# A change to a kernel

A Trainium2 kernel in raw Bass. Each change is traced through the code before it is run; then its result is given, and at the end why.

## The inputs

From the reference program:

~~~python
kernel_name = 'mk_early_fusion_d1_tok_img1024_r4_b84700'
~~~

The reference program's inputs, by name, type and shape:

~~~text
x: float32 [32, 3, 96, 96]
txt: float32 [32, 32, 256]
L0_tok_W: float32 [256, 768]
L0_tok_b: float32 [256]
L0_tok_class_token: float32 [1, 1, 256]
L0_tok_pos_embedding: float32 [1, 37, 256]
L0_attn_wq_lat: float32 [256, 64]
L0_attn_wk_lat: float32 [256, 64]
L0_attn_wv_lat: float32 [256, 64]
L0_attn_wq_heads: float32 [64, 256]
L0_attn_wk_heads: float32 [64, 256]
L0_attn_wv_heads: float32 [64, 256]
L0_attn_w_proj: float32 [256, 256]
L0_attn_b_proj: float32 [256]
L0_ffn_ln_g: float32 [256]
L0_ffn_ln_b: float32 [256]
L0_ffn_bn_g: float32 [256]
L0_ffn_bn_b: float32 [256]
L0_ffn_bn_mean: float32 [256]
L0_ffn_bn_var: float32 [256]
L0_ffn_Wr: float32 [256, 8]
L0_ffn_br: float32 [8]
L0_ffn_W_down: float32 [8, 256, 64]
L0_ffn_b_down: float32 [8, 64]
L0_ffn_W_up: float32 [8, 64, 256]
L0_ffn_b_up: float32 [8, 256]
~~~

## The kernel

This version passes the check below. Parts that the changes do not touch are left out, as marked.

~~~python
from contextlib import ExitStack
import numpy as np
import concourse.bass as bass
from concourse import mybir
ALU = mybir.AluOpType
ACT = mybir.ActivationFunctionType
F32 = mybir.dt.float32
BF16 = mybir.dt.bfloat16
I32 = mybir.dt.int32
U32 = mybir.dt.uint32
AX_X = mybir.AxisListType.X
ds = bass.ds
P = 128
B = 32
NPATCH, NTXT = 36, 32
T = 1 + NPATCH + NTXT
TP = T + 1
C = 256
KC = C // P
KX = 3 * 16 * 16 // P
RT = 4
NPT, NTT = NPATCH // RT, NTXT // RT
# ... lines 23 to 52 stand in the diff
        h0c = sb("h0c", [B, C])
        xT = sb("xT", [P, KC, B * TP])
# ... lines 55 to 61 stand in the diff
        wlqv = sb("wlqv", [P, KC, P])
        wlk = sb("wlk", [P, KC, P])
        whq = sb("whq", [LAT, C])
        whk = sb("whk", [LAT, C])
        whv = sb("whv", [P, C])
        latqv = sb("latqv", [P, GN])
        latk = sb("latk", [P, GN])
        wp = sb("wp", [P, KC, C])
        bp = sb("bp", [P, C])
        tokb = sb("tokb", [P, C])
# ... lines 72 to 81 left out
        wsel = sb("wsel", [P, G, WPK])
        hid = sb("hid", [HID + 1, G, T])
        xh = sb("xh", [P, 3, 2, C])
        xhc = sb("xhc", [B, C])
        st = sb("st", [P, 3, 2, 6])
        mv = sb("mv", [P, 3, 2, 2])
        sd = sb("sd", [P, 3, 2])
        rs = sb("rs", [P, 3, 2])
        ytile = sb("ytile", [P, 2, KC, P])
        h1 = sb("h1", [P, 2, C])
        zh = sb("zh", [P, 2, C])
        area = sb("area", [P, KX * C + 3 * KX * P + NPT * C])
# ... lines 94 to 107 stand in the diff
        ntop = sb("ntop", [B, 1])
        ex = sb("ex", [B, EXPERTS])
        exs = sb("exs", [B, 1])
        exr = sb("exr", [B, 1])
        pr = sb("pr", [B, EXPERTS])
        ptop = sb("ptop", [B, 8])
        pidx = sb("pidx", [B, 8], U32)
        gate_col = sb("gate_col", [B, P])
        idx_col = sb("idx_col", [B, 1])
        gate = sb("gate", [P, B])
        idx = sb("idx", [1, B], I32)
# ... lines 119 to 128 stand in the diff
        cls_dve, cls_sqrt, cls_x, bn_dve = sem("cls_dve"), sem("cls_sqrt"), sem("cls_x"), sem("bn_dve")
# ... lines 130 to 145 stand in the diff
            def load_patch(j, t):
                sp.dma_start(xin[:, t, :, :], patches[j, :, :, :]).then_inc(l_x[t], 16)
            load_patch(0, 0)
            sp.dma_start(wt[:, KX // 2:KX, :], wtok[:, KX // 2:KX, :]).then_inc(l_wt, 16)
            load_patch(1, 1)
            load_patch(2, 2)
            sp.dma_start(tokb[:, :], tok_b).then_inc(l_tokb, 16)
            sp.dma_start(posb, pos_rows).then_inc(l_pos, 16)
            for j in range(3, NPT):
                sp.wait_ge(patch_mm, j - 2)
                load_patch(j, j % 3)
            sp.dma_start(wall[:, :, :], experts).then_inc(l_wall, 16)
            with sp.Fori(0, NG) as i:
                sp.wait_ge(out_done, i * G + G)
                sp.dma_start(out[ds(i, 1), :, :].rearrange("o p n -> (o p) n"),
                             oT[:, ds(i, 1), :, :].rearrange("p o k n -> p (o k n)")).then_inc(stored, 16)
            sp.wait_ge(stored, 16 * NG)
        @block.gpsimd
        def _(pool):
            pool.memset(ident[:, :], 0.0).then_inc(consts, 1)
            pool.memset(ident_bf[:, :], 0.0).then_inc(consts, 1)
            pool.memset(head_of_row[:, :], 1.0).then_inc(consts, 1)
            pool.memset(seq_of_row[:, :], 1.0).then_inc(consts, 1)
# ... lines 169 to 175 stand in the diff
                pool.affine_select(out=m[:, :], in_=m[:, :], compare_op=ALU.is_ge, fill=0.0, base=0,
                                   pattern=[[-per, cnt]], channel_multiplier=1).then_inc(consts, 1)
                pool.wait_ge(consts, IDENTITIES + 1 + 2 * n)
                pool.affine_select(out=m[:, :], in_=m[:, :], compare_op=ALU.is_ge, fill=0.0, base=per - 1,
                                   pattern=[[per, cnt]], channel_multiplier=-1).then_inc(consts, 1)
            pad = xT[:, :, :].rearrange("p k (b t) -> p k b t", t=TP)[:, :, :, T:TP]
            pool.memset(pad, 0.0).then_inc(consts, 1)
            pool.wait_ge(l_pos, 16)
# ... lines 184 to 218 stand in the diff
                                 y4[:, :, :, ds(1 + j * RT, RT)]).then_inc(ytile_cp, 1)
            pool.wait_ge(yT_cp, B)
            gather_ytile(0, 0)
            gather_ytile(1, 1)
            with pool.Fori(1, NT // 2) as i:
                for t in range(2):
                    pool.wait_ge(proj_mm, i * 2 + t)
                    gather_ytile(i * 2 + t, t)
            pool.wait_ge(proj_mm, NT)
            gather_ytile(NT - 1, 0)
            pool.wait_ge(l_wall, 16)
            pool.wait_ge(r_dve, 11)
            def pick(b, t):
                e = pool.value_load(idx[0:1, ds(b, 1)], min_val=0, max_val=EXPERTS - 1)
                pool.tensor_copy(wsel[:, t:t + 1, :], wall[:, ds(e, 1), :]).then_inc(wsel_cp, 1)
            for t in range(G):
                pick(t, t)
            with pool.Fori(1, NG) as i:
                for t in range(G):
                    pool.wait_ge(up_mm, i * G + t - G + 1)
                    pick(i * G + t, t)
        @block.scalar
        def _(act):
            act.dma_start(wt[:, 0:KX // 2, :], wtok[:, 0:KX // 2, :]).then_inc(l_wt, 16)
            act.dma_start(h0c[:, :], cls_tok).then_inc(l_cls, 16)
            act.dma_start(xhc[:, :], pos_cls).then_inc(l_cls, 16)
            act.dma_start(colp[:, :, :], cols).then_inc(l_cols, 16)
# ... lines 246 to 252 stand in the diff
            act.dma_start(whk[:, :], w_heads_k).then_inc(l_wattn, 16)
            act.dma_start(whv[LAT:P, :], w_heads_v).then_inc(l_wattn, 16)
            act.dma_start(wp[:, :, :], w_proj).then_inc(l_wproj, 16)
            act.dma_start(bp[:, :], b_proj).then_inc(l_wproj, 16)
            x4 = xT[:, :, :].rearrange("p k (b t) -> p k b t", t=TP)
            act.wait_ge(consts, FILLED)
            act.wait_ge(bn_dve, 1)
            act.activation(bn_tmp[:, :], bn_scale[:, :], ACT.Sqrt).then_inc(cls_sqrt, 1)
            act.wait_ge(cls_dve, 3)
            act.activation(sd[0:B, 0, 0:1], mv[0:B, 0, 0, 1:2], ACT.Sqrt, bias=eps_col[0:B, :]).then_inc(cls_sqrt, 1)
            act.wait_ge(xpose_a, 1)
            act.copy(x4[:, :, :, 0:1].rearrange("p k b o -> p k (b o)"),
                     ps[:, 6, 0:KC * B].rearrange("p (k b) -> p k b", k=KC)).then_inc(xT_done, 1)
            def evac_tiles(j, t, with_txt=True):
                act.wait_ge(xpose_a, j + 2)
                for u, at in ((0, 1), (1, 1 + NPATCH)):
                    if u and not with_txt:
                        continue
                    last = act.copy(
                        x4[:, :, :, j * RT + at:(j + 1) * RT + at],
# ... lines 273 to 278 left out
            for j in range(NPT):
                deviations(j, j % 3)
                if j:
                    evac_tiles(j - 1, (j - 1) % 3)
            evac_tiles(NPT - 1, (NPT - 1) % 3, with_txt=False)
            def latqv_out(g, first=False):
                act.wait_ge(latqv_mm, g + 1)
                if not first:
                    act.wait_ge(q_mm, g)
# ... lines 288 to 328 stand in the diff
            r4 = h1T[:, :, :].rearrange("p k (b t) -> p k b t", t=TP)
            def deviation_c(n, s, rows):
                act.wait_ge(aggr_c, n + 1)
                act.activation(sd[0:rows, s, 0:1], mv[0:rows, s, 0, 1:2], ACT.Sqrt, bias=eps2_col[0:rows, :],
                               scale=1.0 + EPS).then_inc(sqrt_c, 1)
            def evac_c(n, s, at, cnt):
                act.wait_ge(xpose_c, n + 1)
                for k in range(KC):
                    act.activation(z4[:, k, :, ds(at, cnt)],
# ... lines 338 to 340 left out
                src = ps[:, 6 + s, 0:KC * B * cnt].rearrange("p (k b s) -> p k b s", k=KC, s=cnt)
                if cnt == 1:
                    act.copy(r4[:, :, :, 0], src[:, :, :, 0]).then_inc(h1T_cp, 1)
                else:
                    act.copy(r4[:, :, :, ds(at, cnt)], src).then_inc(h1T_cp, 1)
# ... lines 346 to 348 left out
            with act.Fori(0, (NT - 3) // 2) as i:
# ... lines 350 to 357 left out
            act.activation(ex[:, :], lg[:, :], ACT.Exp, bias=ntop[:, :], accum_out=exs[:, :]).then_inc(r_act, 1)
            act.wait_ge(hid_ones, 1)
            def relu(b, t, first=False):
                act.wait_ge(down_mm, b + 1)
                if not first:
                    act.wait_ge(up_mm, b - G + 1)
                act.activation(hid[0:HID, t, :], ps[0:HID, t % 2, 0:T], ACT.Relu,
                               bias=wsel[0:HID, t, WPK - 1:WPK]).then_inc(relu_done, 1)
            for t in range(G):
                relu(t, t, first=True)
            with act.Fori(1, NG) as i:
                for t in range(G):
                    relu(i * G + t, t)
        @block.tensor
        def _(pe):
            pe.wait_ge(consts, IDENTITIES)
            pe.wait_ge(cls_x, 1)
            for k in range(KC):
                last = nc.tensor.transpose(ps[:, 6, k * B:(k + 1) * B], xhc[:, k * P:(k + 1) * P],
                                           ident[0:B, 0:B])
            last.then_inc(xpose_a, 1)
            def products(j, t, turn, first=False):
# ... lines 380 to 382 left out
                for k in range(KX):
                    last = nc.tensor.matmul(ps[:, t, 0:C], xin[:, t, k, :], wt[:, k, :], start=(k == 0),
                                            stop=(k == KX - 1))
                last.then_inc(patch_mm, 1)
            def transposes(j, t, first=False, with_txt=True):
# ... lines 388 to 390 left out
                for u in range(2 if with_txt else 1):
                    for k in range(KC):
                        c = (2 * u + k) * P
                        last = nc.tensor.transpose(ps[:, 3 + t, c:c + P], xh[:, t, u, k * P:(k + 1) * P],
                                                   ident[:, :])
                last.then_inc(xpose_a, 1)
            pe.wait_ge(l_wt, 32)
            for j in range(NPT):
# ... lines 399 to 401 left out
            transposes(NPT - 1, (NPT - 1) % 3, with_txt=False)
            def latents(g, first=False):
                cols_ = ds(g * GN, GN)
# ... lines 405 to 416 left out
            def heads(g, first=False):
                pe.wait_ge(latqv_cp, g + 1)
                for u in range(2):
                    if not first:
                        pe.wait_ge((v_cpd, v_cpa)[u], g)
                    for w in range(2):
                        s = 2 * u + w
                        last = nc.tensor.matmul(ps[0:TP, 6 + u, w * C:(w + 1) * C],
                                                latqv[LAT:P, s * TP:(s + 1) * TP], whv[LAT:P, :],
                                                start=True, stop=True)
                    last.then_inc(v_mm, 1)
                if not first:
                    pe.wait_ge(q_cp, g)
# ... lines 430 to 434 left out
                if not first:
                    pe.wait_ge(k_cp, g)
# ... lines 437 to 439 left out
                last.then_inc(k_mm, 1)
            pe.wait_ge(l_wattn, 16 * 5)
            pe.wait_ge(xT_done, NPT + 1)
            pe.wait_ge(consts, PADDING)
            latents(0, first=True)
            latents(1)
            heads(0, first=True)
            with pe.Fori(1, NG - 1) as i:
# ... lines 448 to 524 stand in the diff
                if not cls:
                    pe.wait_ge(ytile_cp, n)
                for k in range(KC):
                    lhsT = y4[:, k, :, 0] if cls else ytile[:, 1 - s, k, :]
                    last = nc.tensor.matmul(ps[0:rows, s, 0:C], lhsT, wp[:, k, :], start=(k == 0),
                                            stop=(k == KC - 1))
                last.then_inc(proj_mm, 1)
            def ln2_out(n, s, cls=False, end=False):
                rows = B if cls else P
                pe.wait_ge(zh_done, n + 1)
                for k in range(KC):
                    nc.tensor.transpose(ps[:, 2 + s, k * rows:(k + 1) * rows], zh[0:rows, s, k * P:(k + 1) * P],
                                        ident[0:rows, 0:rows])
                for k in range(KC):
                    nc.tensor.transpose(ps[:, 6 + s, k * rows:(k + 1) * rows], h1[0:rows, s, k * P:(k + 1) * P],
                                        ident[0:rows, 0:rows])
                for k in range(KC):
                    last = nc.tensor.matmul(ps[:, 4 + k, 0:B], zh[0:rows, s, k * P:(k + 1) * P],
                                            ident[0:B, 0:B] if cls else seq_of_row[:, :], start=cls, stop=end,
                                            skip_group_check=True)
                last.then_inc(xpose_c, 1)
            pe.wait_ge(yT_cp, B)
            pe.wait_ge(l_wproj, 32)
# ... lines 548 to 558 left out
            with pe.Fori(1, (NT - 3) // 2) as i:
# ... lines 560 to 564 left out
            ln2_out(NT, NT % 2, end=True)
# ... lines 566 to 571 left out
            nc.tensor.matmul(ps[:, 4, 0:B], gate_col[:, :], ident[0:B, 0:B], start=True, stop=True)
            nc.tensor.matmul(ps[0:1, 5, 0:B], idx_col[:, :], ident[0:B, 0:B], start=True, stop=True)\
                .then_inc(r_bcast, 1)
            def down(b, t):
                for k in range(KC):
                    last = nc.tensor.matmul(ps[0:HID, t % 2, 0:T], wsel[:, t, k * HID:(k + 1) * HID],
                                            zT[:, k, ds(b * TP, T)], start=(k == 0), stop=(k == KC - 1))
# ... lines 579 to 585 left out
            def ffn_step(b, t, first=False, end=False):
                if not end:
# ... lines 588 to 592 left out
                if not end:
                    down(b + 2, (t + 2) % G)
# ... lines 595 to 598 left out
            for b in range(G):
                ffn_step(b, b, first=(b < 2))
            with pe.Fori(1, NG - 1) as i:
                for t in range(G):
                    ffn_step(i * G + t, t)
            for b in range(B - G, B):
                ffn_step(b, b % G, end=(b + 2 >= B))
        @block.vector
        def _(dve):
            nc.vector.memset(hid[HID:HID + 1, :, :], 1.0).then_inc(hid_ones, 1)
            dve.wait_ge(l_cols, 48)
            nc.vector.tensor_scalar(bn_scale[:, :], colp[:, 5, :], EPS, None, ALU.add).then_inc(bn_dve, 1)
            dve.wait_ge(cls_sqrt, 1)
            nc.vector.reciprocal(bn_scale[:, :], bn_tmp[:, :]).then_inc(bn_dve, 1)
            dve.wait_ge(bn_dve, 2)
            nc.vector.tensor_tensor(bn_scale[:, :], bn_scale[:, :], colp[:, 2, :], ALU.mult).then_inc(bn_dve, 1)
            nc.vector.tensor_tensor(zs_shift[:, :], colp[:, 1, :], colp[:, 4, :], ALU.subtract).then_inc(bn_dve, 1)
            dve.wait_ge(bn_dve, 4)
            nc.vector.scalar_tensor_tensor(zs_scale[:, :], bn_scale[:, :], 1.0 / T, colp[:, 0, :], ALU.mult,
                                           ALU.mult).then_inc(bn_dve, 1)
            nc.vector.tensor_tensor(bn_tmp[:, :], zs_shift[:, :], bn_scale[:, :], ALU.mult).then_inc(bn_dve, 1)
# ... lines 620 to 628 left out
            nc.vector.reciprocal(rs[0:B, 0, 0:1], sd[0:B, 0, 0:1]).then_inc(cls_dve, 1)
            dve.wait_ge(cls_dve, 4)
            nc.vector.tensor_scalar(xhc[:, :], h0c[:, :], mv[0:B, 0, 0, 0:1], rs[0:B, 0, 0:1], ALU.subtract,
                                    ALU.mult).then_inc(cls_x, 1)
            def ln1(j, t, first=False, with_txt=True):
                nu = 2 if with_txt else 1
                if with_txt:
                    nc.vector.bn_stats(st[:, t, 1, :], h0[:, j + NPT, :])
                dve.wait_ge(patch_mm, j + 1)
                nc.vector.tensor_tensor(h0[:, j, :], ps[:, t, 0:C], posb[:, j, :], ALU.add).then_inc(h_added, 1)
# ... lines 639 to 645 left out
                nc.vector.reciprocal(rs[:, t, 0:nu], sd[:, t, 0:nu]).then_inc(recip_a, 1)
# ... lines 647 to 649 left out
                for u in range(nu):
                    last = nc.vector.tensor_scalar(xh[:, t, u, :], h0[:, j + u * NPT, :], mv[:, t, u, 0:1], rs[:, t, u:u + 1],
                                                   ALU.subtract, ALU.mult)
                last.then_inc(norm_a, 1)
            dve.wait_ge(cls_x, 1)
            dve.wait_ge(l_txt, 16)
            dve.wait_ge(posb_done, 1)
            for j in range(NPT):
                ln1(j, j % 3, first=(j < 3), with_txt=(j < NTT))
            def latk_out(g, first=False):
                dve.wait_ge(latk_mm, g + 1)
                if not first:
                    dve.wait_ge(k_mm, g)
# ... lines 663 to 719 stand in the diff
                dve.wait_ge(proj_mm, n + 1)
                nc.vector.tensor_tensor(h1[0:rows, s, :], ps[0:rows, s, 0:C], old, ALU.add).then_inc(h1_done, 1)
            def take_stats(n, s, rows=P):
                dve.wait_ge(h1_done, n + 1)
                nc.vector.bn_stats(st[0:rows, s, 0, :], h1[0:rows, s, :]).then_inc(stats_c, 1)
            def merge_stats(s, rows=P):
                nc.vector.bn_aggr(mv[0:rows, s, 0, :], st[0:rows, s, 0, :]).then_inc(aggr_c, 1)
            def invert(n, s, rows=P):
                dve.wait_ge(sqrt_c, n + 1)
                nc.vector.reciprocal(rs[0:rows, s, 0:1], sd[0:rows, s, 0:1]).then_inc(recip_c, 1)
            def standardise(n, s, rows=P):
                dve.wait_ge(recip_c, n + 1)
                nc.vector.tensor_scalar(zh[0:rows, s, :], h1[0:rows, s, :], mv[0:rows, s, 0, 0:1],
                                        rs[0:rows, s, 0:1], ALU.subtract, ALU.mult).then_inc(zh_done, 1)
# ... lines 734 to 746 left out
            with dve.Fori(0, (NT - 3) // 2) as i:
# ... lines 748 to 757 left out
            for k in range(KC):
                last = nc.vector.tensor_scalar(zbn[:, k, :], ps[:, 4 + k, 0:B], zs_scale[:, k:k + 1],
                                               zs_shift[:, k:k + 1], ALU.mult, ALU.add)
# ... lines 761 to 766 left out
            nc.vector.tensor_scalar(ntop[:, :], top[:, 0:1], -1.0, None, ALU.mult).then_inc(r_dve, 1)
            dve.wait_ge(r_act, 1)
            nc.vector.reciprocal(exr[:, :], exs[:, :]).then_inc(r_dve, 1)
            dve.wait_ge(r_dve, 5)
            nc.vector.tensor_scalar(pr[:, :], ex[:, :], exr[:, 0:1], None, ALU.mult).then_inc(r_dve, 1)
# ... lines 772 to 777 left out
            nc.vector.tensor_copy(gate_col[:, :], ptop[:, 0:1].to_broadcast([B, P])).then_inc(r_dve, 1)
# ... lines 779 to 781 left out
            def finish(b, g, t):
                dve.wait_ge(up_mm, b + 1)
                nc.vector.scalar_tensor_tensor(
                    oT[:, ds(g, 1), :, t * T:(t + 1) * T].rearrange("p o k n -> p (o k) n"),
                    ps[:, 2 + t % 2, 0:KC * T].rearrange("p (k n) -> p k n", k=KC), gate[:, ds(b, 1)],
                    h1T[:, :, ds(b * TP, T)], ALU.mult, ALU.add).then_inc(out_done, 1)
            dve.wait_ge(h1T_cp, NT + 1)
            dve.wait_ge(r_dve, 12)
            with dve.Fori(0, NG) as i:
                for t in range(G):
                    finish(i * G + t, i, t)
_OUT = (NG, P, KC * G * T)
def kernel(**inputs):
    import concourse.bacc as bacc
    from concourse.bass_utils import run_bass_kernel_spmd as run
    a = {k: np.asarray(v) for k, v in inputs.items()}
    con = np.ascontiguousarray
    x = a["x"].reshape(B, 3, 6, 16, 6, 16).transpose(0, 2, 4, 1, 3, 5).reshape(B, NPT, RT, KX, P)
    patches = x.transpose(1, 4, 3, 0, 2).reshape(NPT, P, KX, P)
    tiled = lambda w: w.reshape(-1, P, w.shape[-1]).transpose(1, 0, 2)
    pos = a["L0_tok_pos_embedding"][0]
    pos_rows = np.broadcast_to(pos[1:1 + NPATCH].reshape(NPT, RT, C).transpose(1, 0, 2), (B, RT, NPT, C))
    rows = lambda r, n: np.broadcast_to(r.reshape(1, -1), (n, r.size))
    col = lambda r: r.reshape(KC, P).T
    up_ = np.zeros((EXPERTS, P, C), np.float32)
    up_[:, 0:HID] = a["L0_ffn_W_up"]
    up_[:, HID] = a["L0_ffn_b_up"]
# ... lines 809 to 818 stand in the diff
        pos_rows=pos_rows.reshape(P, NPT, C), tok_b=rows(a["L0_tok_b"], P),
        cls_tok=rows(a["L0_tok_class_token"], B), pos_cls=rows(pos[0], B),
        w_lat_qv=tiled(np.concatenate([a["L0_attn_wq_lat"], a["L0_attn_wv_lat"]], 1)),
        w_lat_k=tiled(np.concatenate([a["L0_attn_wk_lat"]] * 2, 1)), w_heads_q=a["L0_attn_wq_heads"], w_heads_k=a["L0_attn_wk_heads"],
# ... lines 823 to 830 stand in the diff
    out = nc.dram_tensor("out_rows", _OUT, F32, kind="ExternalOutput").ap()
    early_fusion(nc, *args, out)
    r = run(nc, [arrays], core_ids=[0])
    got = np.asarray(r.results[0]["out_rows"])
    got = got.reshape(NG, P, KC, G, T).transpose(0, 3, 4, 2, 1)
    return con(got.reshape(B, T, C))
~~~

## The check

Each version is built for the chip and then run in the instruction-level simulator with its race detector on. The run must end, and the outputs must be finite and agree with the reference within bounds. A version can fail by a data race, a semaphore race, a deadlock, NaN or inf, wrong values, a read of memory that it has not written, or a refusal by the build. The simulator fills memory that was never written with NaN and refuses most reads of bytes that still belong to an earlier tile. The race detector takes semaphore waits and drains, with what follows from them, as order. Queue order serves between TensorE's matmuls and transposes, except in the row-tile case below; on another engine it does not order a compute instruction's write after an earlier compute instruction's read, whatever the distance. It also counts as data races, when nothing orders them, two engines on one PSUM bank and 32-partition quadrant, reads included; two matmuls from different row tiles of one tiling mode into one bank and quadrant; and two Pool instructions in which different Q7 cores both read or both write the same 16 partitions, the cores being counted from each operand's start partition. A wait on an engine's compute instruction covers its earlier compute instructions. Most reads of SBUF or PSUM bytes last written under another tensor's name are refused, padding included.

## Change 1, to the kernel above

~~~diff
--- before.py
+++ after.py
@@ -23,30 +23,26 @@
 NT = NPT + NTT
 HEADS, HD, LAT = 16, 16, 64
 HH = P // HD
-QB, NQ = 14, TP // 14
-ROWS = HH * QB
+HQ = 4
+HC = HQ * TP
+VS = P // HQ
 G = 4
 GN = G * TP
 NG = B // G
 EXPERTS, HID = 8, 64
-VW = HD + 1
 EPS = 1e-5
 NEG = -1e30
 WPK = KC * HID + C + 1
-def width(i):
-    return QB * (i + 1)
-def offset(i):
-    return QB * i * (i + 1)
 def early_fusion(nc, patches, wtok, txt, pos_rows, tok_b, cls_tok, pos_cls, w_lat_qv, w_lat_k, w_heads_q,
-                 w_heads_k, w_heads_v, w_proj, b_proj, cols, w_router, b_router, experts, causal, out):
+                 w_heads_k, w_heads_v, w_proj, b_proj, cols, w_router, b_router, experts, out):
     with ExitStack() as ctx:
         def sb(name, shape, dt=F32):
             return ctx.enter_context(nc.sbuf_tensor(name, shape, dt))
         def sem(name):
             return ctx.enter_context(nc.semaphore(name))
         ident = sb("ident", [P, P])
-        ident_bf = sb("ident_bf", [ROWS, ROWS], BF16)
-        mask = sb("mask", [ROWS, offset(NQ)], BF16)
+        ident_bf = sb("ident_bf", [TP, TP], BF16)
+        mask = sb("mask", [TP, HQ, TP], BF16)
         head_of_row = sb("head_of_row", [P, HH])
         seq_of_row = sb("seq_of_row", [P, B])
         h0 = sb("h0", [P, NT, C])
@@ -55,7 +51,7 @@
         qT = sb("qT", [P, KC, B * TP])
         kT = sb("kT", [P, KC, B * TP])
         yT = sb("yT", [P, KC, B * TP])
-        v = sb("v", [TP, B, HEADS, VW])
+        v = sb("v", [TP, B, C])
         zT, h1T = xT, qT
         oT = kT[:, :, :].rearrange("p k n -> p (k n)")[:, 0:NG * KC * G * T]\
             .rearrange("p (g k n) -> p g k n", g=NG, k=KC)
@@ -94,14 +90,23 @@
         wt = area[:, 0:KX * C].rearrange("p (k n) -> p k n", k=KX)
         xin = area[:, KX * C:KX * C + 3 * KX * P].rearrange("p (s k n) -> p s k n", s=3, k=KX)
         posb = area[:, KX * C + 3 * KX * P:].rearrange("p (j n) -> p j n", j=NPT)
-        n_q, n_d, n_p = 2 * HEADS * TP, 2 * 2 * NQ * TP, 2 * HEADS * TP
-        qblk = area[:, 0:n_q].rearrange("p (s f i h q) -> p s f i h q", s=2, f=2, i=NQ, h=HH)
-        dif = area[0:ROWS, n_q:n_q + n_d].rearrange("p (s f i n) -> p s f i n", s=2, f=2, i=NQ)
-        prob = area[0:TP, n_q + n_d:n_q + n_d + n_p].rearrange("p (s h n) -> p s h n", s=2, h=HEADS)
-        maskf = h1[0:ROWS, :, :].rearrange("p s n -> p (s n)")[:, 0:offset(NQ)]
-        mx = sb("mx", [ROWS, 2, NQ, 2])
-        rc = sb("rc", [TP, 2, HEADS])
-        yn = sb("yn", [TP, 2, C])
+        at = 0
+        def piece(rows, dims):
+            nonlocal at
+            n = int(np.prod(dims))
+            flat = area[0:rows, at:at + n]
+            at += n
+            names = " ".join("abcd"[:len(dims)])
+            return flat.rearrange(f"p ({names}) -> p {names}", **dict(zip("abcd", dims)))
+        kblk = piece(P, (KC, 2, HQ, TP))
+        dif = piece(TP, (KC, 2, HQ, TP))
+        prob = piece(TP, (KC, 2, HQ, TP))
+        qs = piece(P, (2, KC, TP))
+        vs = piece(TP, (2, HEADS, VS))
+        yraw = piece(P, (KC, 2, TP))
+        mx = sb("mx", [TP, KC, 2, HQ])
+        rc = sb("rc", [TP, HEADS])
+        yn = sb("yn", [TP, C])
         zbn = sb("zbn", [P, KC, B])
         lg = sb("lg", [B, EXPERTS])
         top = sb("top", [B, 8])
@@ -119,10 +124,9 @@
         ps = ctx.enter_context(nc.psum_tensor("ps", [P, 8, 512], F32))
         l_wt, l_txt, l_pos, l_tokb, l_cls = (sem(n) for n in ("l_wt", "l_txt", "l_pos", "l_tokb", "l_cls"))
         l_x = [sem(f"l_x{t}") for t in range(3)]
-        l_wattn, l_wproj, l_cols, l_wall, l_mask = (sem(n) for n in
-                                                    ("l_wattn", "l_wproj", "l_cols", "l_wall", "l_mask"))
+        l_wattn, l_wproj, l_cols, l_wall = (sem(n) for n in ("l_wattn", "l_wproj", "l_cols", "l_wall"))
         consts, posb_done, bproj_done = sem("consts"), sem("posb_done"), sem("bproj_done")
-        mask_done, dif_init, hid_ones = sem("mask_done"), sem("dif_init"), sem("hid_ones")
+        mask_done, vs_ones, hid_ones = sem("mask_done"), sem("vs_ones"), sem("hid_ones")
         patch_mm, h_added, stats_a, aggr_a, sqrt_a, recip_a, norm_a, xpose_a, xT_done = (
             sem(n) for n in ("patch_mm", "h_added", "stats_a", "aggr_a", "sqrt_a", "recip_a", "norm_a",
                              "xpose_a", "xT_done"))
@@ -130,16 +134,18 @@
         latqv_mm, latk_mm, latqv_cp, latk_cp, v_mm, q_mm, k_mm, q_cp, k_cp, v_cpa, v_cpd = (
             sem(n) for n in ("latqv_mm", "latk_mm", "latqv_cp", "latk_cp", "v_mm", "q_mm", "k_mm", "q_cp",
                              "k_cp", "v_cpa", "v_cpd"))
-        qblk_done, score_mm, max_done, sub_done, prob_xp, exp_done, pv_mm, rec_done, ynorm, yT_xp, yT_cp = (
-            sem(n) for n in ("qblk_done", "score_mm", "max_done", "sub_done", "prob_xp", "exp_done", "pv_mm",
-                             "rec_done", "ynorm", "yT_xp", "yT_cp"))
+        qs_done, kblk_done, vs_done, score_mm, max_done, sub_done, prob_xp, exp_done = (
+            sem(n) for n in ("qs_done", "kblk_done", "vs_done", "score_mm", "max_done", "sub_done",
+                             "prob_xp", "exp_done"))
+        pv_mm, yraw_cp, yraw_xp, rec_done, ynorm, yT_xp, yT_cp = (
+            sem(n) for n in ("pv_mm", "yraw_cp", "yraw_xp", "rec_done", "ynorm", "yT_xp", "yT_cp"))
         ytile_cp, proj_mm, h1_done, stats_c, aggr_c, sqrt_c, recip_c, zh_done, xpose_c, zT_cp, h1T_cp = (
             sem(n) for n in ("ytile_cp", "proj_mm", "h1_done", "stats_c", "aggr_c", "sqrt_c", "recip_c",
                              "zh_done", "xpose_c", "zT_cp", "h1T_cp"))
         r_dve, r_act, r_logit, r_bcast = sem("r_dve"), sem("r_act"), sem("r_logit"), sem("r_bcast")
         wsel_cp, down_mm, relu_done, up_mm, out_done, stored = (
             sem(n) for n in ("wsel_cp", "down_mm", "relu_done", "up_mm", "out_done", "stored"))
-        FILLED, IDENTITIES, PADDING, V_ONES = 6, 8, 13, 14
+        FILLED, IDENTITIES, PADDING = 6, 8, 13
         block = ctx.enter_context(nc.Block())
         @block.sync
         def _(sp):
@@ -169,7 +175,7 @@
             pool.memset(eps_col[:, :], EPS).then_inc(consts, 1)
             pool.memset(eps2_col[:, :], EPS * EPS).then_inc(consts, 1)
             pool.wait_ge(consts, FILLED)
-            for m, n in ((ident, P), (ident_bf, ROWS)):
+            for m, n in ((ident, P), (ident_bf, TP)):
                 pool.affine_select(out=m[:, :], in_=m[:, :], compare_op=ALU.not_equal, fill=1.0, base=0,
                                    pattern=[[-1, n]], channel_multiplier=1).then_inc(consts, 1)
             for n, (m, per, cnt) in enumerate(((head_of_row, HD, HH), (seq_of_row, RT, B))):
@@ -184,35 +190,57 @@
             pool.wait_ge(l_tokb, 16)
             pool.tensor_tensor(posb, posb, tokb[:, :].unsqueeze(1).to_broadcast([P, NPT, C]), ALU.add)\
                 .then_inc(posb_done, 1)
-            pool.memset(v[:, :, :, :], 1.0).then_inc(consts, 1)
-            pool.wait_ge(l_mask, 16)
-            pool.tensor_copy(mask[:, :], maskf).then_inc(mask_done, 1)
+            pool.memset(mask[:, :, :], 0.0).then_inc(mask_done, 1)
+            pool.wait_ge(mask_done, 1)
+            pool.affine_select(out=mask[:, :, :], in_=mask[:, :, :], compare_op=ALU.is_ge, fill=NEG, base=0,
+                               pattern=[[0, HQ], [-1, TP]], channel_multiplier=1).then_inc(mask_done, 1)
             pool.wait_ge(norm_a, NPT)
             pool.wait_ge(cls_x, 1)
             pool.wait_ge(l_wproj, 16 * 2)
-            pool.memset(dif, NEG).then_inc(dif_init, 1)
+            pool.memset(vs, 1.0).then_inc(vs_ones, 1)
             pool.tensor_tensor(h0[:, :, :], h0[:, :, :], bp[:, :].unsqueeze(1).to_broadcast([P, NT, C]),
                                ALU.add).then_inc(bproj_done, 1)
             pool.tensor_tensor(h0c[:, :], h0c[:, :], bp[0:B, :], ALU.add).then_inc(bproj_done, 1)
-            def build_qblk(b, t, first=False):
-                if not first:
-                    pool.wait_ge(score_mm, b - 1)
-                for f in range(2):
-                    last = pool.tensor_tensor(
-                        qblk[:, t, f, :, :, :],
-                        qT[:, f, ds(b * TP, TP)].rearrange("p (i q) -> p i q", q=QB).unsqueeze(2)
-                        .to_broadcast([P, NQ, HH, QB]),
-                        head_of_row[:, :].unsqueeze(1).unsqueeze(3).to_broadcast([P, NQ, HH, QB]), ALU.mult)
-                last.then_inc(qblk_done, 1)
+            def take_queries(b, t, first=False):
+                if not first:
+                    pool.wait_ge(score_mm, b * 2 - 2)
+                pool.tensor_copy(qs[:, t, :, :], qT[:, :, ds(b * TP, TP)]).then_inc(qs_done, 1)
+            def build_kblk(b, f, first=False):
+                if not first:
+                    pool.wait_ge(score_mm, b * 2 + f - 1)
+                pool.tensor_tensor(
+                    kblk[:, f, :, :, :].rearrange("p c h k -> p (c h) k"),
+                    kT[:, f, ds(b * TP, TP)].unsqueeze(1).to_broadcast([P, HH, TP]),
+                    head_of_row[:, :].unsqueeze(2).to_broadcast([P, HH, TP]), ALU.mult).then_inc(kblk_done, 1)
+            def take_values(b, t, first=False):
+                if not first:
+                    pool.wait_ge(pv_mm, b * 2 - 2)
+                pool.tensor_copy(vs[:, t, :, 0:HD],
+                                 v[:, ds(b, 1), :].rearrange("p o (h d) -> p (o h) d", d=HD))\
+                    .then_inc(vs_done, 1)
             pool.wait_ge(patch_mm, NPT)
-            pool.wait_ge(consts, V_ONES)
             pool.wait_ge(q_cp, 1)
-            build_qblk(0, 0, first=True)
-            build_qblk(1, 1, first=True)
+            pool.wait_ge(k_cp, 1)
+            take_queries(0, 0, first=True)
+            take_queries(1, 1, first=True)
+            build_kblk(0, 0, first=True)
+            build_kblk(0, 1, first=True)
             pool.wait_ge(q_cp, NG)
+            pool.wait_ge(k_cp, NG)
+            pool.wait_ge(v_cpa, NG)
+            pool.wait_ge(v_cpd, NG)
+            pool.wait_ge(vs_ones, 1)
+            take_values(0, 0, first=True)
+            build_kblk(1, 0)
+            build_kblk(1, 1)
+            take_values(1, 1, first=True)
             with pool.Fori(1, B // 2) as i:
                 for t in range(2):
-                    build_qblk(i * 2 + t, t)
+                    b = i * 2 + t
+                    take_queries(b, t)
+                    build_kblk(b, 0)
+                    build_kblk(b, 1)
+                    take_values(b, t)
             y4 = yT[:, :, :].rearrange("p k (b t) -> p k b t", t=TP)
             def gather_ytile(j, slot):
                 pool.tensor_copy(ytile[:, slot, :, :].rearrange("p k (b s) -> p k b s", s=RT),
@@ -246,7 +274,6 @@
             act.dma_start(wr[:, :, :], w_router).then_inc(l_cols, 16)
             act.dma_start(br[:, :], b_router).then_inc(l_cols, 16)
             act.dma_start(h0[:, NPT:NT, :], txt).then_inc(l_txt, 16)
-            act.dma_start(maskf, causal).then_inc(l_mask, 16)
             act.dma_start(wlqv[:, :, :], w_lat_qv).then_inc(l_wattn, 16)
             act.dma_start(wlk[:, :, :], w_lat_k).then_inc(l_wattn, 16)
             act.dma_start(whq[:, :], w_heads_q).then_inc(l_wattn, 16)
@@ -288,41 +315,57 @@
                 act.copy(latqv[:, :], ps[:, 0, 0:GN]).then_inc(latqv_cp, 1)
             def qv_out(g):
                 act.wait_ge(v_mm, g * 2 + 2)
-                act.copy(v[:, ds(g * G + 2, 2), :, 0:HD],
-                         ps[0:TP, 7, :].rearrange("p (b h d) -> p b h d", b=2, h=HEADS)).then_inc(v_cpa, 1)
+                act.copy(v[:, ds(g * G + 2, 2), :],
+                         ps[0:TP, 7, :].rearrange("p (b n) -> p b n", b=2)).then_inc(v_cpa, 1)
                 act.wait_ge(q_mm, g + 1)
                 act.activation(qT[:, :, ds(g * GN, GN)], ps[:, 2:4, 0:GN], ACT.Copy,
                                scale=float(HD) ** -0.5).then_inc(q_cp, 1)
-            act.wait_ge(consts, V_ONES)
             latqv_out(0, first=True)
             with act.Fori(0, NG - 1) as i:
                 act.wait_ge(v_mm, i * 2 + 2)
-                act.copy(v[:, ds(i * G + 2, 2), :, 0:HD],
-                         ps[0:TP, 7, :].rearrange("p (b h d) -> p b h d", b=2, h=HEADS)).then_inc(v_cpa, 1)
+                act.copy(v[:, ds(i * G + 2, 2), :],
+                         ps[0:TP, 7, :].rearrange("p (b n) -> p b n", b=2)).then_inc(v_cpa, 1)
                 latqv_out(i + 1)
                 act.wait_ge(q_mm, i + 1)
                 act.activation(qT[:, :, ds(i * GN, GN)], ps[:, 2:4, 0:GN], ACT.Copy,
                                scale=float(HD) ** -0.5).then_inc(q_cp, 1)
             qv_out(NG - 1)
+            def exps(b, f, first=False):
+                n = b * 2 + f
+                if not first:
+                    act.wait_ge(pv_mm, n - 1)
+                for c in range(2):
+                    act.wait_ge(prob_xp, n * 2 + c + 1)
+                    act.activation(prob[:, f, c, :, :].rearrange("p h n -> p (h n)"), ps[0:TP, 4 + c, 0:HC],
+                                   ACT.Exp).then_inc(exp_done, 1)
+            def yraw_out(b, f, first=False):
+                n = b * 2 + f
+                act.wait_ge(pv_mm, n + 1)
+                if not first:
+                    act.wait_ge(yraw_xp, n - 1)
+                act.copy(yraw[:, f, :, :].rearrange("p c n -> p (c n)"),
+                         ps[:, 6, f * 2 * TP:(f + 1) * 2 * TP]).then_inc(yraw_cp, 1)
             def yT_out(b):
                 act.wait_ge(yT_xp, b + 1)
-                act.copy(yT[:, :, ds(b * TP, TP)], ps[:, 7, 0:KC * TP].rearrange("p (k n) -> p k n", k=KC))\
-                    .then_inc(yT_cp, 1)
-            def exps(b, t, first=False):
-                if not first:
-                    act.wait_ge(pv_mm, b - 1)
-                for k in range(3):
-                    act.wait_ge(prob_xp, b * 3 + k + 1)
-                    ni = min(2, NQ - 2 * k)
-                    src = ps[0:TP, 2 + k, 0:ni * 2 * ROWS].rearrange("p (i h q) -> p i h q", i=ni, q=QB)
-                    dst = prob[:, t, :, 2 * k * QB:(2 * k + ni) * QB].rearrange("p h (i q) -> p i h q", q=QB)
-                    act.activation(dst, src, ACT.Exp).then_inc(exp_done, 1)
+                act.copy(yT[:, :, ds(b * TP, TP)],
+                         ps[:, 6, HC:HC + KC * TP].rearrange("p (k n) -> p k n", k=KC)).then_inc(yT_cp, 1)
+            act.wait_ge(patch_mm, NPT)
             exps(0, 0, first=True)
-            exps(1, 1, first=True)
+            exps(0, 1, first=True)
+            yraw_out(0, 0, first=True)
+            exps(1, 0)
+            yraw_out(0, 1, first=True)
+            exps(1, 1)
+            yraw_out(1, 0)
             with act.Fori(1, B // 2) as i:
                 for t in range(2):
-                    yT_out(i * 2 + t - 2)
-                    exps(i * 2 + t, t)
+                    b = i * 2 + t
+                    exps(b, 0)
+                    yraw_out(b - 1, 1)
+                    yT_out(b - 2)
+                    exps(b, 1)
+                    yraw_out(b, 0)
+            yraw_out(B - 1, 1)
             yT_out(B - 2)
             yT_out(B - 1)
             z4 = zT[:, :, :].rearrange("p k (b t) -> p k b t", t=TP)
@@ -448,77 +491,99 @@
                 latents(i + 1)
                 heads(i)
             heads(NG - 1)
-            def scores(b, t, first=False):
-                pe.wait_ge(qblk_done, b + 1)
-                if not first:
-                    pe.wait_ge(sub_done, b - 1)
-                bank = ps[0:ROWS, t, :]
-                nc.tensor.matmul(bank[:, 0:offset(NQ)], ident_bf[:, :], mask[:, :], start=True, stop=False,
-                                 skip_group_check=True)
-                for i in range(NQ):
-                    for f in range(2):
-                        c, w = offset(i) + f * width(i), width(i)
-                        last = nc.tensor.matmul(bank[:, c:c + w], qblk[:, t, f, i, :, :].rearrange("p h q -> p (h q)"),
-                                                kT[:, f, ds(b * TP, w)], start=False,
-                                                stop=(i == NQ - 1 and f == 1), skip_group_check=True)
+            def scores(b, f, t, first=False):
+                n = b * 2 + f
+                if f == 0:
+                    pe.wait_ge(qs_done, b + 1)
+                pe.wait_ge(kblk_done, n + 1)
+                if not first:
+                    pe.wait_ge(sub_done, n - 1)
+                for c in range(2):
+                    bank = ps[0:TP, 2 * f + c, 0:HC]
+                    nc.tensor.matmul(bank, ident_bf[:, :], mask[:, :, :].rearrange("p h k -> p (h k)"),
+                                     start=True, stop=False)
+                    last = nc.tensor.matmul(bank, qs[:, t, f, :],
+                                            kblk[:, f, c, :, :].rearrange("p h k -> p (h k)"), start=False,
+                                            stop=True)
                 last.then_inc(score_mm, 1)
-            def prob_transposes(b, t, first=False):
-                pe.wait_ge(sub_done, b + 1)
-                for k in range(3):
+            def prob_transposes(b, f, first=False):
+                n = b * 2 + f
+                pe.wait_ge(sub_done, n + 1)
+                for c in range(2):
                     if not first:
-                        pe.wait_ge(exp_done, b * 3 - 2 + k)
-                    for n, i in enumerate(range(2 * k, min(2 * k + 2, NQ))):
-                        for f in range(2):
-                            c = (2 * n + f) * ROWS
-                            last = nc.tensor.transpose(ps[0:TP, 2 + k, c:c + ROWS], dif[:, t, f, i, :],
-                                                       ident[0:ROWS, 0:ROWS])
+                        pe.wait_ge(exp_done, n * 2 - 1 + c)
+                    for h in range(HQ):
+                        last = nc.tensor.transpose(ps[0:TP, 4 + c, h * TP:(h + 1) * TP], dif[:, f, c, h, :],
+                                                   ident[0:TP, 0:TP])
                     last.then_inc(prob_xp, 1)
-            def weighted_values(b, t, first=False):
-                pe.wait_ge(exp_done, b * 3 + 3)
-                if not first:
-                    pe.wait_ge(ynorm, b - 1)
-                for h in range(HEADS):
-                    last = nc.tensor.matmul(ps[0:TP, 5 + t, h * VW:(h + 1) * VW], prob[:, t, h, :],
-                                            v[:, ds(b, 1), h, :].rearrange("p o d -> p (o d)"),
-                                            start=True, stop=True)
+            def weighted_values(b, f, t, first=False, after_y=False):
+                n = b * 2 + f
+                pe.wait_ge(exp_done, n * 2 + 2)
+                if f == 0:
+                    pe.wait_ge(vs_done, b + 1)
+                if not first:
+                    pe.wait_ge(yraw_cp, n)
+                if after_y:
+                    pe.wait_ge(yT_cp, b - 1)
+                for c in range(2):
+                    for h in range(HQ):
+                        last = nc.tensor.matmul(ps[h * VS:(h + 1) * VS, 6, (2 * f + c) * TP:(2 * f + c + 1) * TP],
+                                                vs[:, t, f * HH + c * HQ + h, :], prob[:, f, c, h, :],
+                                                start=True, stop=True, tile_position=(0, h * VS),
+                                                skip_group_check=True)
                 last.then_inc(pv_mm, 1)
-            def y_transposes(b, t, first=False):
+            def yraw_transposes(b, f, first=False):
+                n = b * 2 + f
+                pe.wait_ge(yraw_cp, n + 1)
+                if not first:
+                    pe.wait_ge(ynorm, b)
+                for c in range(2):
+                    at = (2 * f + c) * P
+                    last = nc.tensor.transpose(ps[0:TP, 7, at:at + P], yraw[:, f, c, :], ident[:, :])
+                last.then_inc(yraw_xp, 1)
+            def y_transposes(b, last=False):
                 pe.wait_ge(ynorm, b + 1)
-                if not first:
-                    pe.wait_ge(yT_cp, b)
-                for k in range(KC):
-                    last = nc.tensor.transpose(ps[:, 7, k * TP:(k + 1) * TP], yn[:, t, k * P:(k + 1) * P],
-                                               ident[0:TP, 0:TP])
-                last.then_inc(yT_xp, 1)
-            pe.wait_ge(mask_done, 1)
+                pe.wait_ge(yraw_cp, b * 2 + (2 if last else 4))
+                for k in range(KC):
+                    done = nc.tensor.transpose(ps[:, 6, HC + k * TP:HC + (k + 1) * TP],
+                                               yn[:, k * P:(k + 1) * P], ident[0:TP, 0:TP])
+                done.then_inc(yT_xp, 1)
+            def attend(b, t, end=False):
+                early = b if isinstance(b, int) else 4
+                scores(b, 1, t, first=(early == 0))
+                prob_transposes(b, 0, first=(early == 0))
+                if early > 0:
+                    weighted_values(b - 1, 1, 1 - t)
+                    yraw_transposes(b - 1, 0, first=(early == 1))
+                if not end:
+                    scores(b + 1, 0, 1 - t)
+                if early > 1:
+                    y_transposes(b - 2)
+                prob_transposes(b, 1)
+                weighted_values(b, 0, t, first=(early == 0), after_y=(early > 1))
+                if early > 0:
+                    yraw_transposes(b - 1, 1, first=(early == 1))
+            pe.wait_ge(mask_done, 2)
             pe.wait_ge(latqv_cp, NG)
             pe.wait_ge(latk_cp, NG)
+            scores(0, 0, 0, first=True)
+            pe.wait_ge(q_cp, NG)
             pe.wait_ge(k_cp, NG)
-            scores(0, 0, first=True)
-            scores(1, 1, first=True)
-            pe.wait_ge(q_cp, NG)
             pe.wait_ge(v_cpa, NG)
             pe.wait_ge(v_cpd, NG)
-            prob_transposes(0, 0, first=True)
-            scores(2, 0)
-            prob_transposes(1, 1)
-            weighted_values(0, 0, first=True)
-            def attend(b, t, end=False):
-                if not end:
-                    scores(b + 1, 1 - t)
-                y_transposes(b - 2, t, first=isinstance(b, int) and b == 2)
-                prob_transposes(b, t)
-                weighted_values(b - 1, 1 - t, first=isinstance(b, int) and b == 2)
-            for b in range(2, 4):
+            for b in range(4):
                 attend(b, b % 2)
             with pe.Fori(2, B // 2 - 1) as i:
                 for t in range(2):
                     attend(i * 2 + t, t)
             for b in range(B - 2, B):
                 attend(b, b % 2, end=(b + 1 == B))
-            y_transposes(B - 2, 0)
-            weighted_values(B - 1, 1)
-            y_transposes(B - 1, 1)
+            weighted_values(B - 1, 1, 1)
+            yraw_transposes(B - 1, 0)
+            y_transposes(B - 2)
+            yraw_transposes(B - 1, 1)
+            pe.wait_ge(yT_cp, B - 1)
+            y_transposes(B - 1, last=True)
             y4 = yT[:, :, :].rearrange("p k (b t) -> p k b t", t=TP)
             def project(n, s, cls=False):
                 rows = B if cls else P
@@ -663,57 +728,51 @@
                 nc.vector.tensor_copy(latk[0:LAT, :], ps[0:LAT, 1, 0:GN]).then_inc(latk_cp, 1)
             def kv_out(g):
                 dve.wait_ge(v_mm, g * 2 + 1)
-                nc.vector.tensor_copy(v[:, ds(g * G, 2), :, 0:HD],
-                                      ps[0:TP, 6, :].rearrange("p (b h d) -> p b h d", b=2, h=HEADS))\
+                nc.vector.tensor_copy(v[:, ds(g * G, 2), :],
+                                      ps[0:TP, 6, :].rearrange("p (b n) -> p b n", b=2))\
                     .then_inc(v_cpd, 1)
                 dve.wait_ge(k_mm, g + 1)
                 nc.vector.tensor_copy(kT[:, :, ds(g * GN, GN)], ps[:, 4:6, 0:GN]).then_inc(k_cp, 1)
-            dve.wait_ge(consts, V_ONES)
             latk_out(0, first=True)
             with dve.Fori(0, NG - 1) as i:
                 kv_out(i)
                 latk_out(i + 1)
             kv_out(NG - 1)
-            def shift(b, t, first=False):
-                dve.wait_ge(score_mm, b + 1)
-                def block(i):
-                    return ps[0:ROWS, t, offset(i):offset(i + 1)].rearrange("p (f w) -> p f w", f=2)
-                for i in range(NQ):
-                    last = nc.vector.tensor_reduce(mx[:, t, i, :], block(i), AX_X, ALU.max)
-                last.then_inc(max_done, 1)
-                dve.wait_ge(max_done, b + 1)
-                if not first:
-                    dve.wait_ge(prob_xp, b * 3 - 3)
-                for i in range(NQ):
-                    w = width(i)
-                    last = nc.vector.tensor_tensor(dif[:, t, :, i, 0:w], block(i),
-                                                   mx[:, t, i, :].unsqueeze(2).to_broadcast([ROWS, 2, w]),
-                                                   ALU.subtract)
-                last.then_inc(sub_done, 1)
-            def normalise(b, t, first=False):
-                dve.wait_ge(pv_mm, b + 1)
-                o = ps[0:TP, 5 + t, 0:HEADS * VW].rearrange("p (h d) -> p h d", d=VW)
-                nc.vector.reciprocal(rc[:, t, :], o[:, :, HD]).then_inc(rec_done, 1)
+            def shift(b, f, first=False):
+                n = b * 2 + f
+                scores_ = ps[0:TP, 2 * f:2 * f + 2, 0:HC].rearrange("p c (h k) -> p c h k", k=TP)
+                dve.wait_ge(score_mm, n + 1)
+                nc.vector.tensor_reduce(mx[:, f, :, :], scores_, AX_X, ALU.max).then_inc(max_done, 1)
+                dve.wait_ge(max_done, n + 1)
+                if not first:
+                    dve.wait_ge(prob_xp, n * 2 - 2)
+                nc.vector.tensor_tensor(dif[:, f, :, :, :], scores_,
+                                        mx[:, f, :, :].unsqueeze(3).to_broadcast([TP, 2, HQ, TP]),
+                                        ALU.subtract).then_inc(sub_done, 1)
+            def normalise(b, first=False):
+                o = ps[0:TP, 7, :].rearrange("p (h d) -> p h d", d=VS)
+                dve.wait_ge(yraw_xp, b * 2 + 2)
+                nc.vector.reciprocal(rc[:, :], o[:, :, HD]).then_inc(rec_done, 1)
                 dve.wait_ge(rec_done, b + 1)
                 if not first:
-                    dve.wait_ge(yT_xp, b - 1)
-                nc.vector.tensor_tensor(yn[:, t, :].rearrange("p (h d) -> p h d", d=HD), o[:, :, 0:HD],
-                                        rc[:, t, :].unsqueeze(2).to_broadcast([TP, HEADS, HD]), ALU.mult)\
+                    dve.wait_ge(yT_xp, b)
+                nc.vector.tensor_tensor(yn[:, :].rearrange("p (h d) -> p h d", d=HD), o[:, :, 0:HD],
+                                        rc[:, :].unsqueeze(2).to_broadcast([TP, HEADS, HD]), ALU.mult)\
                     .then_inc(ynorm, 1)
-            dve.wait_ge(dif_init, 1)
-            shift(0, 0, first=True)
-            shift(1, 1, first=True)
-            shift(2, 0)
-            normalise(0, 0, first=True)
-            shift(3, 1)
-            normalise(1, 1, first=True)
-            with dve.Fori(1, B // 2 - 1) as i:
+            dve.wait_ge(patch_mm, NPT)
+            for b in range(4):
+                shift(b, 0, first=(b == 0))
+                if b > 1:
+                    normalise(b - 2, first=(b == 2))
+                shift(b, 1, first=(b == 0))
+            with dve.Fori(2, B // 2) as i:
                 for t in range(2):
                     b = i * 2 + t
-                    shift(b + 2, t)
-                    normalise(b, t)
-            normalise(B - 2, 0)
-            normalise(B - 1, 1)
+                    shift(b, 0)
+                    normalise(b - 2)
+                    shift(b, 1)
+            normalise(B - 2)
+            normalise(B - 1)
             def add_residual(n, s, j, cls=False):
                 rows = B if cls else P
                 old = h0c[:, :] if cls else h0[:, ds(j, 1), :].rearrange("p o n -> p (o n)")
@@ -809,10 +868,6 @@
     bd = np.zeros((EXPERTS, P, 1), np.float32)
     bd[:, 0:HID, 0] = a["L0_ffn_b_down"]
     down_ = a["L0_ffn_W_down"].reshape(EXPERTS, KC, P, HID).transpose(0, 2, 1, 3).reshape(EXPERTS, P, KC * HID)
-    causal = np.zeros((HH, QB, offset(NQ)), np.float32)
-    for i in range(NQ):
-        late = np.arange(width(i))[None, :] > i * QB + np.arange(QB)[:, None]
-        causal[:, :, offset(i):offset(i + 1)] = np.tile(np.where(late, np.float32(NEG), np.float32(0)), (1, 2))
     arrays = dict(
         patches=patches, wtok=tiled(a["L0_tok_W"].T),
         txt=a["txt"].reshape(B, NTT, RT, C).transpose(0, 2, 1, 3).reshape(P, NTT, C),
@@ -823,8 +878,7 @@
         w_heads_v=a["L0_attn_wv_heads"], w_proj=tiled(a["L0_attn_w_proj"]), b_proj=rows(a["L0_attn_b_proj"], P),
         cols=np.stack([col(a["L0_ffn_" + n]) for n in ("ln_g", "ln_b", "bn_g", "bn_b", "bn_mean", "bn_var")], 1),
         w_router=tiled(a["L0_ffn_Wr"]), b_router=rows(a["L0_ffn_br"], B),
-        experts=np.concatenate([down_, up_, bd], 2).transpose(1, 0, 2),
-        causal=causal.reshape(ROWS, offset(NQ)))
+        experts=np.concatenate([down_, up_, bd], 2).transpose(1, 0, 2))
     nc = bacc.Bacc("TRN2", target_bir_lowering=False, num_devices=1)
     arrays = {f"in_{k}": con(v) for k, v in arrays.items()}
     args = [nc.dram_tensor(k, v.shape, F32, kind="ExternalInput").ap() for k, v in arrays.items()]
~~~

### Trace

1. Hunks in diff order.
 - Constants: `HQ=4`, `HC=280`, `VS=32` replace the query blocks; `causal` leaves the signature.
 - `ident_bf` becomes [70,70], `mask` [70,4,70] bf16, `v` [70,32,256].
 - `area` is recut into `kblk`, `dif`, `prob`, `qs`, `vs`, `yraw`; `mx` is reshaped, `rc` and `yn` lose their double buffer.
 - Semaphores: `l_mask`, `dif_init`, `qblk_done` go; `vs_ones`, `qs_done`, `kblk_done`, `vs_done`, `yraw_cp`, `yraw_xp` come.
 - Pool: mask by `affine_select`, `vs` ones, then `take_queries`, `build_kblk`, `take_values`.
 - ACT: `exps` on banks 4/5, `yraw_out` and `yT_out` on bank 6.
 - PE: scores in banks 0-3, column-tiled values in bank 6, `yraw` transposes in bank 7.
 - DVE: `shift` per half f, `normalise` from bank 7.
 - Host: `causal` is no longer built or passed.

2. Space. `area` holds 1536+2304+2304=6144 floats. The pieces are `kblk` 0-1120, `dif` -2240, `prob` -3360, `qs` -3640, `vs` -4664, `yraw` -4944. They fit, and `v` shrinks. `causal` was last before `out`, so the argument order still matches.

3. Old contents of `area`. `wt` is 0-1536, `xin` -3840, `posb` from 3840. Pool writes `kblk`/`qs` after `pool.wait_ge(patch_mm, NPT)`, DVE writes `dif` and ACT `prob` after the same wait. `vs` covers `posb` bytes: its memset follows `pool.wait_ge(norm_a, NPT)`, past DVE's `posb` reads. ACT's `yraw` write follows `pv_mm`, hence `vs_done`, hence that wait. All are views of one tensor, so no foreign-name read arises.

4. Mask. The expression p-k>=0 keeps 0 and otherwise fills -1e30, so query rows see keys k<=q. The in-place select waits for `mask_done` 1, and PE waits for 2. Every column of `dif` is now written (4×70 per c), so losing the NEG fill of `dif` exposes nothing. Pad key 69 is seen by pad query 69 only.

5. Layout. `kblk[f,c,h,k]` is kT times `head_of_row[c*4+h]`; lhsT `qs` [128,70] gives queries × 280 in bank 2f+c. The transposes give [k,q] in bank 4+c, and Exp fills `prob[f,c,h,:]`. The values matmul takes head f*8+c*4+h with [70,32] stationary, giving 32 rows at partition 32h; row 16 is the sum, because `vs` columns 16-31 stay 1.0. Transposed into bank 7 at (2f+c)*128, head g lies at 32g, as `o` with d=VS reads. `rc` takes column 16. The layout is correct.

6. Are the column tiles legal and ordered? Output starts 0/32/64/96 match `tile_position=(0, h*VS)`, which the Trainium skill's tensor-engine page requires. K=70 starts at row 0 for all four, so no two row tiles meet, and the quadrants are disjoint. Each matmul is its own group (`start=True, stop=True`), so cleared bits harm no partial sum. `y_transposes` uses columns 280-419 of bank 6, inside 512.

7. First use of the banks. `scores(0,0)` takes 0/1 after `latqv_cp` and `latk_cp` reach NG. Before banks 2-7, PE waits for `q_cp`, `k_cp`, `v_cpa`, `v_cpd` at NG. No stale reader remains.

8. Pool and PE trips. `scores(0,0)` needs `qs_done` 1 and `kblk_done` 1, from batch group 0 (`q_cp`, `k_cp` 1). `scores(0,1)` needs `kblk_done` 2. `scores(1,0)` needs `kblk_done` 3, for which Pool waits `score_mm` 1; it also passes `take_values(0)`, which needs no attention result. At b=2 Pool waits `score_mm` 2, 3, 4 and `pv_mm` 2, while PE has reached `score_mm` 4 and `pv_mm` 3 by the end of `attend(1)`. Reuse of `kblk[f]` waits for score n-2; `qs[t]` waits for 2b-2, both halves of b-2; `vs[t]` likewise through `pv_mm`.

9. ACT and PE at b=0..2. ACT runs exps 00, 01, yraw 00, exps 10, yraw 01, exps 11, yraw 10. PE `prob_transposes(0,1)` waits `exp_done` 1,2. `weighted_values(0,1)` waits `yraw_cp` 1, met after exps 01, whose transposes were already issued. `weighted_values(1,0)` waits `yraw_cp` 2; ACT reaches it after exps 10, which needs `prob_xp` 6, given earlier in `attend(1)`. `attend(2)`: `weighted_values(1,1)` needs `yraw_cp` 3; `yraw_transposes(1,0)` needs `ynorm` 1, for which DVE has passed `shift(2,0)` (`score_mm` 5, `prob_xp` 6) and `yraw_xp` 2. `y_transposes(0)` needs `yraw_cp` 4, met by `yraw_out(1,1)` before ACT's `yT_out(0)`. No cycle appears.

10. Middle trip, b general. Can ACT read bank 6 while PE writes? `weighted_values` n waits `yraw_cp` n, so all previous copies are out. `y_transposes(b-2)` waits `yraw_cp` 2b, equal to the pv groups issued. The next values matmul waits `yT_cp` b-1 through `after_y`. Bank 6 is alternated strictly. Bank 7: `yraw_transposes` of b waits `ynorm` b, so `normalise(b-1)` has finished reading. Banks 4/5: `exp_done` 2n-1+c covers n-1. Banks 0-3: `sub_done` n-1 covers n-2, the same pair.

11. Same-engine reuse on DVE. Single `rc`: the reciprocal of b overwrites what the multiply of b-1 read. It waits `yraw_xp` 2b+2, and PE raised that after `ynorm` b, so an order exists. `mx[f]`: the reduce waits `score_mm` n+1, which PE issues after `sub_done` n-1. `yn` waits `yT_xp` b. `dif[f]` waits `prob_xp` 2n-2. `prob[f]` waits `pv_mm` n-1, `yraw[f]` waits `yraw_xp` n-1. All hold.

12. Last trips. `attend(31)` skips the next scores. `weighted_values(31,1)` needs `yraw_cp` 63, ACT's last loop act. `yraw_transposes(31,0)` needs `ynorm` 31: `normalise(30)` waits `yraw_xp` 62 and `yT_xp` 30, both issued. `y_transposes(30)` needs `yraw_cp` 64; `yraw_out(31,1)` needs `pv_mm` 64 and `yraw_xp` 62. Then `yT_cp` 31, and `y_transposes(31, last=True)` needs 64, not 66. DVE's `normalise(31)` needs `yraw_xp` 64. It ends.

13. Removed waits. `consts` 14 guarded only the `v` memset, now gone, and `v` is written wholly by the two copies. Pool reads `v` after both reach NG. `oT` over `kT` and `h1T` over `qT`: Pool's reads precede `kblk_done`/`qs_done`, PE, and then the later writers. `h1` no longer holds the mask.

14. Operand forms. The DVE subtract has three free dims (2,4,70), one PSUM input; the earlier Pool product with [NQ,HH,QB] used as many in the passing code. Pool touches no PSUM and every Pool operand starts at partition 0. Narrow writes to PSUM do not occur.

15. Weighing. No fault was found. The riskiest new access is the shared bank 6 between column-tiled values, y transposes and ACT copies, closed on PE's side by its waits on `yraw_cp` and `yT_cp`. A residual doubt is builder acceptance of the partition-96 output with K=70. A pass is forecast.

Verdict before the run: it passes the check (chance of passing: 86 in 100).

### Result

The version passed the check.

## Why change 1 passed

A near version failed with a data race:

~~~text
PsumBankConflict: PSUM bank conflict (core 0): PE WRITE(ps) and the earlier Activation READ(ps) both use PSUM bank 6, partitions 0-31, and nothing orders them: the earlier instruction is Activation instruction #72 and engine PE is only synchronized with Activation instructions through #71.
Prior Instruction I-556 : ACT TensorCopy wait:S[pv_mm]>=1 out=[dt.float32@area_set+4664:[[6144, 128], [1, 140]]] in=[dt.float32@ps_set+3072:[[4096, 128], [1, 140]]]  update:S[yraw_cp]++1
[cut]
~~~

From that version to this one:

~~~diff
--- before.py
+++ after.py
@@ -554,5 +554,5 @@
                 prob_transposes(b, 0, first=(early == 0))
                 if early > 0:
-                    weighted_values(b - 1, 1, 1 - t, first=(early == 1))
+                    weighted_values(b - 1, 1, 1 - t)
                     yraw_transposes(b - 1, 0, first=(early == 1))
                 if not end:
~~~

Bank 6 was the easiest place to break. `weighted_values(0, 0)` writes its columns 0-139, and ACT copies them out in `yraw_out(0, 0, first=True)`. PE's next value group, `weighted_values(0, 1)`, writes columns 140-279 of the same bank in all four quadrants.

Disjoint columns do not help. The check's own rule, and the Trainium skill's PSUM page, forbid two engines on one bank and 32-partition quadrant without order.

The near version passed `first=(early == 1)` to that second group, so `pe.wait_ge(yraw_cp, n)` with n=1 was skipped. The strongest ACT wait left was `exp_done` 4, raised by the last activation of `exps(0, 1)`. ACT issues the copy just after it. This fits the message: PE is synchronised "through #71", while the reader is #72. The printed copy waits `pv_mm>=1`, reads 140 elements from 3072 (6 × 512) and writes `area` at 4664, where `yraw` begins. The message does not print the PE writer; `weighted_values(0, 1)` is the likely one.

In this version the call drops `first`, so PE waits for `yraw_cp` 1. Only `weighted_values(0, 0)` skips the wait, and no `yraw` copy precedes it. Later, `yraw_cp` 2b holds back `y_transposes(b - 2)`, and `after_y` waits for `yT_cp` b-1 before the next value group.

The trace in hindsight. The forecast was right. Steps 9 and 10 decided it: step 9 gives `weighted_values(0,1)` its wait on `yraw_cp` 1, and step 10 carries the bank 6 alternation to general b.

Step 8 undercounts in "PE has reached `score_mm` 4 and `pv_mm` 3 by the end of `attend(1)`". `attend(1)` also issues `scores(2, 0)`, so `score_mm` is 5; `pv_mm` 3 is right. Pool's waits still close.

Step 3's "`vs` covers `posb` bytes" is incomplete: 3640-3840 lie in `xin`, and the `norm_a` wait covers them too, since DVE waits for `patch_mm` in `ln1`.

The pass settles step 15's doubt about builder acceptance of the partition-96 output with K=70. The kernel on a chip is not run.

To carry over. When several write groups and a second engine's copies share one PSUM bank and 32-partition quadrant, grant a "first" exemption only to a group that no earlier copy there precedes, or whose earlier copies are all already ordered before it, even where the columns are disjoint.
